# A change to a kernel

A Trainium2 kernel in raw Bass. Each change is traced through the code before it is run; then its result is given, and at the end why.

## The inputs

The reference program's inputs, by name, type and shape:

~~~text
L0_attn_x: float32 [4, 512, 256]
L0_attn_W_q: float32 [256, 256]
L0_attn_W_k: float32 [256, 256]
L0_attn_W_v: float32 [256, 256]
L0_attn_W_o: float32 [256, 256]
L0_ffn_Wr: float32 [256, 12]
L0_ffn_br: float32 [12]
L0_ffn_w1: float32 [12, 256, 640]
L0_ffn_b1: float32 [12, 640]
L0_ffn_w2: float32 [12, 640, 256]
L0_ffn_b2: float32 [12, 256]
L0_ffn_Wp1: float32 [256, 128]
L0_ffn_bp1: float32 [128]
L0_ffn_Wp2: float32 [128, 1]
L0_ffn_bp2: float32 [1]
L1_attn_kv_k: float32 [32, 128, 256]
L1_attn_kv_v: float32 [32, 128, 256]
L1_attn_Wq: float32 [256, 256]
L1_attn_Wo: float32 [256, 256]
L1_ffn_gate_w: float32 [8, 256]
L1_ffn_w_gate: float32 [8, 256, 176]
L1_ffn_w_up: float32 [8, 256, 176]
L1_ffn_w_down: float32 [8, 176, 256]
L1_ffn_shgate_w: float32 [256]
L1_ffn_shw_gate: float32 [256, 352]
L1_ffn_shw_up: float32 [256, 352]
L1_ffn_shw_down: float32 [352, 256]
~~~

## The kernel

This version passes the check below. Parts that the changes do not touch are left out, as marked.

~~~python
from contextlib import ExitStack
import concourse.bass as bass
from concourse import mybir
F32 = mybir.dt.float32
F32R = mybir.dt.float32r
BF16 = mybir.dt.bfloat16
F16 = mybir.dt.float16
U32 = mybir.dt.uint32
I32 = mybir.dt.int32
ACT = mybir.ActivationFunctionType
ALU = mybir.AluOpType
X = mybir.AxisListType.X
P = 128
D = 256
KD = D // P
NB = 4
S = 512
NT = NB * S // P
TB = S // P
EPS = 1e-5
E0, TOP0, I0 = 12, 3, 640
NI = I0 // P
PAIRS = TOP0 * NT
NBLK = (TOP0 * NB * S + E0 * (P - 1)) // P
HEADS, DH = 16, 16
KEYS = 4096
NKT = KEYS // P
HG = 4
NG = HEADS // HG
PARTS = 3
QP = 2
SIDE = 3
HALF = 64
ROWS = SIDE * DH + QP
Q_PART = [0, 0, 1]
K_PART = [0, 1, 0]
NP = HG // 2
# ... lines 38 to 44 left out
def build(nc, a, out):
    with ExitStack() as ctx:
        arrivals = ctx.enter_context(ExitStack())
        def sb(name, shape, dt=F32, stack=ctx, side=None):
            return stack.enter_context(nc.sbuf_tensor(name, shape, dt, side=side))
        def sem(name):
            return ctx.enter_context(nc.semaphore(name))
        ps = ctx.enter_context(nc.psum_tensor("banks", [P, 8, 512], F32))
        kparts = nc.dram_tensor("key_parts", [QP, D, KEYS], F32, kind="Internal").ap()
        qparts = nc.dram_tensor("query_parts", [QP, D, NB * S], F32, kind="Internal").ap()
        normed = nc.dram_tensor("normed_rows", [NB * S, D], F32, kind="Internal").ap()
        placed = nc.dram_tensor("expert_rows", [TOP0 * NB * S + NBLK * P, D], F32, kind="Internal").ap()
        x = sb("x", [P, NT, D])
        ident = sb("ident", [P, P])
        xn = sb("xn", [P, TB, D])
        xnT = sb("xnT", [P, KD, S])
        mhalf = sb("mhalf", [P, TB])
        acc = sb("acc", [P, NT, D])
# ... lines 63 to 65 left out
        ones = sb("ones", [P, P])
# ... lines 67 to 69 left out
        wqt = sb("wqt", [P, KD, D])
# ... lines 71 to 99 left out
            def wait(self):
                self.dve.wait_ge(step, self.n)
        def f32(t):
            return t.bitcast(F32)
# ... lines 104 to 107 left out
                self.meanvar = sb("meanvar" + tag, [P, TB, 2], F32, stack)
                self.vareps = sb("vareps" + tag, [P, TB], F32, stack)
                self.rstd = sb("rstd" + tag, [P, TB], F32, stack)
# ... lines 111 to 134 left out
        def norm_scalar(act, n, L):
            act.wait_ge(L.turned, n + 1)
            for k in range(KD):
                nc.scalar.copy(L.xnT[:, k, :], ps[:, L.bank + k, :]).then_inc(L.taken, 1)
# ... lines 139 to 147 left out
        main = Lane("", 0, xn, xnT, ctx, ctx)
# ... lines 149 to 182 left out
        with ExitStack() as l0:
# ... lines 184 to 206 left out
            def load_x(sp, h):
                tiles = slice(h * NT // 2, (h + 1) * NT // 2)
# ... lines 209 to 253 left out
            with ExitStack() as at:
# ... lines 255 to 279 left out
                with nc.Block() as block:
# ... lines 281 to 302 left out
                    def _(pe):
# ... lines 304 to 309 left out
                        def qkv(L, it):
                            B = L.bank
# ... lines 312 to 442 left out
                    def _(dve):
# ... lines 444 to 450 left out
                        def add_result(c, it):
                            L = lanes[c]
                            rows = rows_of(it, c)
# ... lines 454 to 871 left out
        with ExitStack() as l1:
            l1_used = []
            def l1_sems(names):
                made = [l1.enter_context(nc.semaphore(n)) for n in names.split()]
                l1_used.extend(made)
                return made
            kst = [sb(f"kst{i}", [P, NP, KEYS], F32R, l1) for i in range(2)]
            qst = [sb(f"qst{i}", [P, NP, S], F32R, l1) for i in range(NB)]
# ... lines 880 to 894 left out
            q_loaded = l1_sems(" ".join(f"q_loaded{i}" for i in range(NB)))
# ... lines 896 to 899 left out
            q_mm, q_taken, q_split, q_left, q_stored = l1_sems("q_mm q_taken q_split q_left q_stored")
            def load_ones(sp, i, done):
                for r in range(2):
                    row = r * HALF + SIDE * DH
                    sp.dma_start(f32(kst[i][row:row + QP]).rearrange("o h c -> o (h c)").rearrange("o (n c) -> o n c", c=P),
                                 ones[0:QP, :].unsqueeze(1).to_broadcast([QP, NP * KEYS // P, P])).then_inc(done, 16)
            def load_keys_in_turn(sp, i, g, done, before):
                n = before
                for r in range(2):
                    for s in range(SIDE):
                        sp.wait_ge(done, 16 * n)
                        src = kparts[K_PART[s]].rearrange("(q a r) c -> a r q c", a=2, r=DH)[r, :, g * NP:(g + 1) * NP, :]
                        sp.dma_start(f32(kst[i][r * HALF + s * DH:r * HALF + (s + 1) * DH]), src).then_inc(done, 16)
                        n += 1
                sp.wait_ge(done, 16 * n)
            def load_keys(sp, i, g, done, cols=slice(0, KEYS)):
                for r in range(2):
                    for s in range(SIDE):
                        src = kparts[K_PART[s]].rearrange("(q a r) c -> a r q c", a=2, r=DH)[r, :, g * NP:(g + 1) * NP, :]
                        sp.dma_start(f32(kst[i][r * HALF + s * DH:r * HALF + (s + 1) * DH, :, cols]), src[:, :, cols]).then_inc(done, 16)
            def load_values(sp, g, h):
# ... lines 921 to 927 stand in the diff
            def load_query_parts(sp, i, g):
                for r in range(2):
                    for s in range(SIDE):
                        src = qparts[Q_PART[s]].rearrange("(q a r) c -> a r q c", a=2, r=DH)[r, :, g * NP:(g + 1) * NP,
                                                                                            i * S:(i + 1) * S]
                        sp.dma_start(f32(qst[i][r * HALF + s * DH:r * HALF + (s + 1) * DH]), src).then_inc(q_loaded[i], 16)
            def load_zeros(sp, i):
                for r in range(2):
                    row = r * HALF + SIDE * DH
                    sp.dma_start(f32(qst[i][row:row + QP]).rearrange("o h s -> o (h s)").rearrange("o (n c) -> o n c", c=ZC),
                                 zeros[:].unsqueeze(1).to_broadcast([QP, NP * S // ZC, ZC])).then_inc(q_loaded[i], 16)
            def load_queries(sp, i, g):
                load_query_parts(sp, i, g)
                load_zeros(sp, i)
            def store_maxima(sp, H):
                sp.wait_ge(rows_ready, H + 1)
                sp.dma_start(maxima.rearrange("r s (n q j) -> q (r s n) j", q=4, j=32), mrows[:]).then_inc(rows_out, 16)
            def load_maxima(sp, H):
                sp.wait_ge(rows_out, 16 * (H + 1))
                B, h = divmod(H, NP)
                for r in range(2):
                    row = r * HALF + SIDE * DH
                    sp.dma_start(f32(qst[B % NB][row:row + QP, h, :]), maxima[r][:, h * S:(h + 1) * S]).then_inc(rows_in, 16)
            NU = TB * (KEYS // 512) * NP
            NH = NU // NP
            fold = maxp[:].rearrange("p r h t k -> p (r h t k)")[:, 0:2 * VR]
            def max_unit(u, i, keys, base):
                qt, kb, hp = u // 16, (u % 16) // 2, u % 2
                for r in range(2):
                    rows = slice(r * HALF, r * HALF + ROWS)
# ... lines 958 to 968 left out
            def max_total(H):
                return nc.vector.tensor_reduce(new_maxima(H), maxp[:, :, H % NP], X, ALU.max, negate=True)
# ... lines 971 to 973 left out
            def max_low(dve, H):
                dve.wait_ge(high_done, H + 1)
                nc.vector.tensor_tensor(new_parts(H, 1), new_maxima(H), f32(new_parts(H, 0)), ALU.subtract).then_inc(low_done, 1)
            def max_turned(dve, H):
                dve.wait_ge(low_done, H + 1)
# ... lines 979 to 984 stand in the diff
                rows_flat = TOP0 * TB * D
                spare_keys = f32(kst[1][:].rearrange("p h c -> p (h c)"))
                spare_probs = pring[:].rearrange("p n c -> p (n c)")
# ... lines 988 to 1016 stand in the diff
                    if k == KD - 1:
                        mm.then_inc(q_mm, 1)
                def take_queries(act, b):
                    for m in range(KD):
                        act.wait_ge(q_mm, KD * b + m + 1)
                        if m == 0:
                            act.wait_ge(q_stored, 16 * KD * b)
                        nc.scalar.copy(qsp[:, 0, m], ps[:, 2 + m, :]).then_inc(q_split, 1)
                        if b >= 2:
                            act.wait_ge(q_left, KD * (b - 1) + m + 1)
                        nc.scalar.copy(qf[:, m, :], ps[:, 2 + m, :]).then_inc(q_taken, 1)
                def leave(pool, b, m):
# ... lines 1029 to 1034 stand in the diff
                    sp.dma_start(qparts[:, m * P:(m + 1) * P, b * S:(b + 1) * S].rearrange("s p c -> p s c"),
                                 f32(qsp[:, :, m, :])).then_inc(q_stored, 16)
                with nc.Block() as block:
                    @block.sync
                    def _(sp):
# ... lines 1040 to 1042 left out
                        sp.wait_ge(zeros_set, 1)
                        load_zeros(sp, 0)
                        load_ones(sp, 0, keys_in0)
# ... lines 1046 to 1072 stand in the diff
                        for s in range(YO):
                            pool.wait_ge(y_out[s], 16 * len(range(s, NBLK, YO)))
                        nc.gpsimd.memset(zeros[:], 0.0).then_inc(zeros_set, 1)
                        nc.gpsimd.memset(pairs2[:], 1.0)
# ... lines 1077 to 1100 stand in the diff
                            return mm
                        def hidden_factor(n, c0, c1, bank):
                            pe.wait_ge(pooled_done, n + 1)
                            for m in range(KD):
                                mm = nc.tensor.matmul(ps[:, bank, 8:8 + c1 - c0], wp1[:, m, :], pooled[:, m, c0:c1],
                                                      start=(m == 0), stop=(m == KD - 1))
                            mm.then_inc(phi_mm, 1)
# ... lines 1108 to 1115 stand in the diff
                        norm_tensor(pe, 0, main)
                        pe.wait_ge(main.taken, KD)
                        for m in range(KD):
                            for k in range(KD):
                                query_piece(m, k)
                        for i in range(TB):
                            mm = pool_tokens(1, i, 6)
                        mm.then_inc(pooled_mm, 1)
# ... lines 1124 to 1131 stand in the diff
                                    turn_tile(pe, b, i, main)
# ... lines 1133 to 1145 stand in the diff
                                pe.wait_ge(phi_done, 2)
                            if u == TB * FEW // 512:
                                pe.wait_ge(keys_in1, 16 * 2 * SIDE)
                            max_unit(first_unit(u), 0, kst[0], 4 + 2 * (u % 2)).then_inc(max_mm, 1)
# ... lines 1150 to 1156 stand in the diff
                                    mm.then_inc(pooled_mm, 1)
                            if u == FAC_HIDDEN:
                                hidden_factor(2, 2, NB, POOLED_BANK)
                            if u == FAC_SUMMED:
                                summed_factor(2, 2, NB, POOLED_BANK)
                    @block.scalar
                    def _(act):
                        def exp_of(n, c0, c1):
                            act.wait_ge(phi_done, n + 1)
                            nc.scalar.activation(ephi[:, c0:c1], phi[:, c0:c1], ACT.Exp, scale=-1.0).then_inc(ephi_done, 1)
                        for s in block0_used:
                            act.sem_clear(s)
                        exp_of(0, 0, 1)
# ... lines 1170 to 1189 stand in the diff
                                                        ).then_inc(erows_done, 1)
                        def factor_step(i, n, c0, c1, bank):
                            g = slice(c0, c1)
                            if i == 0:
                                dve.wait_ge(pooled_mm, n + 1)
                                nc.vector.tensor_scalar(pooled[:, :, g], ps[:, bank:bank + KD, g], 1.0 / S, None, ALU.mult).then_inc(pooled_done, 1)
                            elif i == 1:
                                dve.wait_ge(phi_mm, 2 * n + 1)
                                ch(nc.vector.tensor_scalar(hp[:, g], ps[:, bank, 8:8 + c1 - c0], bp1[:, 0:1], 0.0, ALU.add, ALU.max))
                            elif i == 2:
                                ch.wait()
                                nc.vector.tensor_scalar(gp[:, g], hp[:, g], wp2[:, 0:1], None, ALU.mult).then_inc(gp_done, 1)
                            elif i == 3:
                                dve.wait_ge(phi_mm, 2 * n + 2)
                                nc.vector.tensor_scalar(phi[:, g], ps[:, bank, 16:16 + c1 - c0], bp2[:, 0:1], None, ALU.add).then_inc(phi_done, 1)
                            elif i == 4:
                                dve.wait_ge(ephi_done, n + 1)
# ... lines 1207 to 1213 left out
                            else:
                                ch.wait()
                                nc.vector.tensor_scalar(fac[:, g], fac[:, g], 1.0, None, ALU.add).then_inc(fac_done, 1)
# ... lines 1217 to 1219 left out
                        def residual(b, n):
                            tiles = slice(TB * b, TB * (b + 1))
                            dve.wait_ge(fac_done, n + 1)
                            ch(nc.vector.scalar_tensor_tensor(out=x[:, tiles, :], in0=acc[:, tiles, :], scalar=fac[:, b:b + 1],
                                                              in1=x[:, tiles, :], op0=ALU.mult, op1=ALU.add))
                            ch.wait()
                        def stats_of(b):
                            tiles = slice(TB * b, TB * (b + 1))
                            for t in range(TB):
                                nc.vector.bn_stats(main.stats[:, t, :], x[:, TB * b + t, :]).then_inc(main.stats_done, 1)
                            dve.wait_ge(main.stats_done, TB * (b + 1))
                            for t in range(TB):
                                nc.vector.bn_aggr(meanvar[:, TB * b + t, :], main.stats[:, t, :]).then_inc(main.aggr_done, 1)
# ... lines 1233 to 1238 stand in the diff
                        dve.wait_ge(main.rstd_done, 1)
                        for t in range(TB):
                            nc.vector.tensor_scalar(xn[:, t, :], x[:, t, :], meanvar[:, t, 0:1], rstd[:, t:t + 1],
                                                    ALU.subtract, ALU.mult).then_inc(main.norm_done, 1)
                        add_rows(1)
                        for m in range(KD):
                            dve.wait_ge(q_mm, m + 1)
                            nc.vector.tensor_copy(qsp[:, 0, m], ps[:, 2 + m, :]).then_inc(q_split, 1)
                            dve.wait_ge(q_split, m + 1)
                            nc.vector.tensor_tensor(qsp[:, 1, m], ps[:, 2 + m, :], f32(qsp[:, 0, m]), ALU.subtract).then_inc(q_left, 1)
                        factors(1, 1, 2, 6)
                        residual(1, 1)
                        stats_of(1)
                        for u in range(NH):
                            if u in ADD:
# ... lines 1254 to 1262 stand in the diff
                        dve.wait_ge(parts_set, 1)
                        max_total(0).then_inc(max_done, 1)
                        max_high(dve, 0)
                        max_low(dve, 0)
                        max_turned(dve, 0)
                        steps[0] = ch.n
                held0.close()
            wgu = sb("wgu", [P, KD, E1, 2, H1], F32, arrivals, "right")
# ... lines 1271 to 1276 stand in the diff
            STAGES = NP * BATCHES
            NM = NKT // 2
            def schedule():
                plan = [[] for _ in range(STAGES * NM)]
                for H in range(STAGES - 1):
                    begin, end = H * NM - (AHEAD if H else 0), (H + 1) * NM - AHEAD
# ... lines 1283 to 1288 stand in the diff
                return plan
            EARLY = 6
            plan = schedule()
            first = [("max", 1, u) for u in range(EARLY)]
            tail = [("turn_out", STAGES - 1, 0), ("turn_back", STAGES - 1, 0)]
            stage_in, score_mm, exp_done, value_mm, sums_taken, unit_mm, unit_taken, sums_in, rec_done, recs_out, spread_in, out_done, packed, late_in, odd_in, added, fold_made = \
                l1_sems("stage_in score_mm exp_done value_mm sums_taken unit_mm unit_taken sums_in rec_done recs_out spread_in "
# ... lines 1296 to 1303 left out
            def wait_unit(eng, n):
                eng.wait_ge(unit_taken, n + 1)
# ... lines 1306 to 1319 left out
            def pack(sp, H):
                B, h = divmod(H, NP)
                g, i = divmod(B, NB)
                sp.wait_ge(out_done, H + 1)
                for j in range(2):
                    row = (g % 2) * HG * DH + (2 * h + j) * DH
                    sp.dma_start(aT[row:row + DH, i, g // 2, :], osb[VR * j:VR * j + DH, :]).then_inc(packed, 16)
            def load_key_part(sp, n, g):
                r, s = divmod(n, SIDE)
                src = kparts[K_PART[s]].rearrange("(q a r) c -> a r q c", a=2, r=DH)[r, :, g * NP:(g + 1) * NP, :]
                sp.dma_start(f32(kst[g % 2][r * HALF + s * DH:r * HALF + (s + 1) * DH]), src).then_inc(stage_in, 16)
            def halves(G):
                ev = plan[G]
                return ev[:(len(ev) + 1) // 2], ev[(len(ev) + 1) // 2:]
            with nc.Block() as block:
                @block.sync
                def _(sp):
                    for H in range(STAGES):
                        B, h = divmod(H, NP)
# ... lines 1339 to 1353 stand in the diff
                                sp.dma_start(wgate[:], a["gateT"].rearrange("(k p) e -> p k e", p=P)).then_inc(gate_in, 16)
                                for k in range(KD):
                                    for f, w in enumerate(("wg", "wu")):
                                        sp.dma_start(wgu[:, k, :, f, :], a[w][k * P:(k + 1) * P, 0:E1 * H1].rearrange("p (e h) -> p e h", e=E1)
# ... lines 1358 to 1362 left out
                        if g + 1 < NG:
                            if H - NP * NB * g < 2 * SIDE:
                                load_key_part(sp, H - NP * NB * g, g + 1)
                            if h == 0:
                                if g and i == 0:
                                    sp.wait_ge(value_mm, NKT * B)
# ... lines 1369 to 1372 left out
                        if H + 1 < STAGES:
                            store_maxima(sp, H + 1)
                            load_maxima(sp, H + 1)
                            sp.wait_ge(rows_in, 16 * 2 * (H + 2))
                        if g + 1 < NG and i < NB - 1 and h == 1:
                            sp.wait_ge(score_mm, NKT * HG * (B + 1))
                            load_queries(sp, i, g + 1)
                    for b in range(2, NB - 1):
                        store_rows(sp, b, NB)
                    sp.wait_ge(rows1_out, 16 * (NB - 1))
# ... lines 1383 to 1389 stand in the diff
                            norm_pool(pool, NB + 1, main)
                        pool.wait_ge(added, H + 1)
                        pool.wait_ge(spread_in, 16 * 2 * (H + 1))
                        nc.gpsimd.tensor_tensor(osb[0:2 * VR], osb[0:2 * VR], bc[:], ALU.mult).then_inc(out_done, 1)
                        if H == STAGES - 3:
                            norm_pool(pool, NB, main)
                    norm_pool(pool, NB + 2, main)
                @block.tensor
                def _(pe):
                    units = 0
                    def scores(H, m, j):
                        B, h = divmod(H, NP)
# ... lines 1402 to 1411 left out
                        rows = slice((j % 2) * HALF, (j % 2) * HALF + ROWS)
                        nc.tensor.matmul(ps[:, score_bank(n), :], kst[g % 2][rows, h, kt * P:(kt + 1) * P], qst[i][rows, h, :],
                                         start=True, stop=True).then_inc(score_mm, 1)
                    def values(G, half):
                        H, m = divmod(G, NM)
                        B, h = divmod(H, NP)
# ... lines 1418 to 1431 left out
                    def front_products(pe, b, n, bank):
                        if n in (2, 4):
                            wait_unit(pe, units - 1)
                        if n in (0, 1):
                            if n == 0:
                                pe.wait_ge(packed, 16 * HG * (BATCHES - NB + b + 1))
# ... lines 1438 to 1441 left out
                        elif n in (2, 3):
                            pe.wait_ge(main.norm_done, TB * (NB + b + 1))
                            for t in range(TB):
                                mm = nc.tensor.transpose(ps[:, bank, t * P:(t + 1) * P], xn[:, t, (n - 2) * P:(n - 1) * P], ident[:])
                        else:
                            pe.wait_ge(gate_in, 16)
# ... lines 1448 to 1453 stand in the diff
                        if units >= 2:
                            wait_unit(pe, units - 2)
                        if units >= LAST_UNIT:
                            wait_unit(pe, units - 1)
                        if kind == "max":
# ... lines 1459 to 1468 stand in the diff
                            pe.wait_ge(sums_taken, i + 1)
                            pe.wait_ge(fold_made, 1)
                            for t in range(TB):
                                mm = nc.tensor.matmul(ps[:, base, t * 2 * VR:(t + 1) * 2 * VR], osb[:, t * P:(t + 1) * P], fold,
                                                      start=True, stop=True)
                        else:
                            for t in range(TB):
                                mm = nc.tensor.transpose(ps[:, base, t * P:(t + 1) * P], outT[:, t * P:(t + 1) * P], ident[:])
# ... lines 1477 to 1510 left out
                def _(act):
                    for G in range(STAGES * NM):
# ... lines 1513 to 1518 left out
                        for j in range(HG):
# ... lines 1520 to 1523 left out
                            nc.scalar.activation(pring[:, n % (2 * HG), :], ps[:, score_bank(n), :], ACT.Exp,
                                                 scale=float(DH) ** -0.5).then_inc(exp_done, 1)
                    act.wait_ge(value_mm, NM * STAGES)
# ... lines 1527 to 1529 left out
                def _(dve):
                    ch = Chain(dve, steps[0])
                    units = 0
                    def unit(kind, i, u):
                        nonlocal units
                        base = unit_bank(units)
                        dve.wait_ge(unit_mm, units + 1)
                        if kind == "max":
                            max_reduce(NP * u + i % NP, i, base).then_inc(unit_taken, 1)
                            if u == NH - 1:
                                wait_unit(dve, units)
                                max_total(i).then_inc(max_done, 1)
# ... lines 1542 to 1547 stand in the diff
                            view = ps[:, base, 0:TB * 2 * VR].rearrange("p (t h c) -> p t h c", t=TB, h=2)
                            ch(nc.vector.reciprocal(orec[:], view[:, :, :, DH]))
                            ch.wait()
                            dst = outT[:].rearrange("p (t q h d) -> p t q h d", t=TB, q=2, h=HG)[:, :, (NG - 1) % 2, HG - 2:HG]
                            for t in range(TB):
                                w = nc.vector.tensor_tensor(dst[:, t], view[:, t, :, 0:DH],
                                                            orec[:, t, :].unsqueeze(2).to_broadcast([P, 2, DH]), ALU.mult)
                            w.then_inc(unit_taken, 1)
                        else:
# ... lines 1557 to 1562 stand in the diff
                    def front_results(b, n, bank):
                        rows = lambda t: x[:, TB * b + t, :]
                        if n in (2, 3):
                            nc.vector.tensor_copy(xT1[b][:, n % 2, :], ps[:, bank, :]).then_inc(unit_taken, 1)
                        elif n in (0, 1):
                            t = TB * b + 2 * n
                            nc.vector.tensor_tensor(x[:, t:t + 2, :].rearrange("p t d -> p (t d)"),
                                                    x[:, t:t + 2, :].rearrange("p t d -> p (t d)"), ps[:, bank, :],
                                                    ALU.add).then_inc(unit_taken, 1)
                            if n == 1:
                                wait_unit(dve, units)
                                norm_stats(dve, NB + b, rows, main)
                                dve.wait_ge(main.rstd_done, NB + b + 1)
                                if b:
                                    dve.wait_ge(rows1_out, 16 * b)
                                for t in range(TB):
                                    nc.vector.tensor_scalar(xn[:, t, :], rows(t), main.meanvar[:, t, 0:1], main.rstd[:, t:t + 1],
                                                            ALU.subtract, ALU.mult).then_inc(main.norm_done, 1)
# ... lines 1581 to 1596 left out
        with ExitStack() as l3:
# ... lines 1598 to 1667 left out
            with nc.Block() as block:
                @block.sync
                def _(sp):
# ... lines 1671 to 1676 left out
                    for b in range(NB):
                        for k in range(TOP1):
                            r0 = k * NB * S + b * S
# ... lines 1680 to 2075 left out
~~~

## The check

Each version is built for the chip and then run in the instruction-level simulator with its race detector on. The run must end, and the outputs must be finite and agree with the reference within bounds. A version can fail by a data race, a semaphore race, a deadlock, NaN or inf, wrong values, a read of memory that it has not written, or a refusal by the build. The simulator fills memory that was never written with NaN and refuses most reads of bytes that still belong to an earlier tile. The race detector takes semaphore waits and drains, with what follows from them, as order. Queue order serves between TensorE's matmuls and transposes, except in the row-tile case below; on another engine it does not order a compute instruction's write after an earlier compute instruction's read, whatever the distance. It also counts as data races, when nothing orders them, two engines on one PSUM bank and 32-partition quadrant, reads included; two matmuls from different row tiles of one tiling mode into one bank and quadrant; and two Pool instructions in which different Q7 cores both read or both write the same 16 partitions, the cores being counted from each operand's start partition. A wait on an engine's compute instruction covers its earlier compute instructions. Most reads of SBUF or PSUM bytes last written under another tensor's name are refused, padding included.

## Change 1, to the kernel above

~~~diff
--- before.py
+++ after.py
@@ -921,7 +921,7 @@
                 c = (g * HG + h) * DH
                 sp.dma_start(vcur[g % 2][:, :, h, 0:DH], a["v"].rearrange("(t p) d -> p t d", p=P)[:, :, c:c + DH]
                              ).then_inc(v_loaded[g % 2], 16)
-            ZC = 64
+            ZC = 32
             zeros = sb("zeros", [QP, ZC], F32, l1)
             zeros_set, = l1_sems("zeros_set")
             Q_DMAS = 2 * (SIDE + 1)
@@ -979,6 +979,22 @@
                 if H:
                     dve.wait_ge(rows_out, 16 * H)
                 nc.vector.transpose(mrows[:], f32(mparts[:]).rearrange("p r s n -> p (r s n)")).then_inc(rows_ready, 1)
+            meanvar = sb("meanvar4", [P, NT, 2], F32, l1)
+            vareps = sb("vareps4", [P, NT], F32, l1)
+            rstd = vareps
+            def pow_of(pool, b):
+                tiles = slice(TB * b, TB * (b + 1))
+                pool.wait_ge(main.var_done, b + 1)
+                nc.gpsimd.tensor_tensor(rstd[:, tiles], vareps[:, tiles], mhalf[:], ALU.pow).then_inc(main.rstd_done, 1)
+            def apply_of(pool, b):
+                pool.wait_ge(main.rstd_done, b + 1)
+                if b == 1:
+                    pool.wait_ge(main.turned, 1)
+                elif b == 3:
+                    pool.wait_ge(q_split, KD * 2 + 1)
+                for t in range(TB * b, TB * (b + 1)):
+                    nc.gpsimd.tensor_scalar(xn[:, t - TB * b, :], x[:, t, :], meanvar[:, t, 0:1], rstd[:, t:t + 1],
+                                            ALU.subtract, ALU.mult).then_inc(main.norm_done, 1)
             with ExitStack() as qs:
                 qf = sb("qf", [P, KD, S], F32, qs)
                 qsp = sb("qsp", [P, QP, KD, S], F32R, qs)
@@ -988,29 +1004,28 @@
                 last_rows = sb("last_rows", [P, rows_flat], F32, qs)
                 sums_flat = [spare_keys[:, 0:rows_flat], spare_keys[:, rows_flat:2 * rows_flat], spare_probs[:, 0:rows_flat], last_rows[:]]
                 expert_sums = [f.rearrange("p (k t d) -> p k t d", k=TOP0, t=TB) for f in sums_flat]
-                meanvar = sb("meanvar4", [P, NT, 2], F32, qs)
-                vareps = sb("vareps4", [P, NT], F32, qs)
-                rstd = sb("rstd4", [P, NT], F32, qs)
                 pooled = sb("pooled", [P, KD, NB], F32, qs)
                 hp, gp, ephi, phi = (sb(n, [P, NB], F32, qs) for n in ("hp", "gp", "ephi", "phi"))
                 erows_in = l1_sems(" ".join(f"erows_in{c}" for c in range(NB)))
-                erows_done, parts_set, pooled_mm, pooled_done, gp_done, phi_done, phi_mm, ephi_done, fac_done = l1_sems(
-                    "erows_done parts_set pooled_mm pooled_done gp_done phi_done phi_mm ephi_done fac_done")
+                q_direct = l1_sems(" ".join(f"q_direct{h}" for h in range(NP)))
+                first_in = l1_sems(" ".join(f"first_in{k}" for k in range(TOP0)))
+                bias_summed, rows_added, pool_add, erows_done, parts_set, pooled_mm, pooled_done, gp_done, phi_done, phi_mm, ephi_done, fac_done = l1_sems(
+                    "bias_summed rows_added pool_add erows_done parts_set pooled_mm pooled_done gp_done phi_done phi_mm ephi_done fac_done")
                 keys_in1, = l1_sems("keys_in1")
                 FEW = KEYS // 4
-                ADD = {1: 2, 3: 3}
-                POOLED, POOLED_BANK = {2: (2, 0), 3: (2, 2), 5: (3, 0), 6: (3, 2)}, 2
-                FAC_HIDDEN, FAC_SUMMED = 8, 10
-                FACTOR = {7: 0, 9: 1, 10: 2, 12: 3, 13: 4, 14: 5, 15: 6, 16: 7}
-                LATE = {17: 2, 18: 3}
-                PIECE = {u0 + i if i < TB else u1 + i - TB: (b, i) for b, u0, u1 in ((1, 4, 13), (2, 20, 25), (3, 29, NH + 1))
-                         for i in range(TB + KD * KD)}
+                ADD = {1: 2}
+                POOLED, POOLED_BANK = {14: (2, 0), 15: (2, 2), 16: (3, 0), 17: (3, 2)}, 0
+                FAC_HIDDEN, FAC_SUMMED = 19, 21
+                FACTOR = {18: 0, 20: 1, 21: 2, 23: 3, 24: 4, 25: 5, 26: 6, 27: 7}
+                RESIDUAL = {28: 2, 30: 3}
+                PIECE = {u0 + i if i < TB else u1 + i - TB: (b, i) for b, u0, u1 in ((1, 5, 10),) for i in range(TB + KD * KD)}
                 def first_unit(n):
                     return 16 * (n % TB) + 2 * (n // TB)
                 def load_sums(sp, c):
                     for k in range(TOP0):
                         r0 = k * NB * S + c * S
-                        sp.dma_start(expert_sums[c][:, k], placed[r0:r0 + S].rearrange("(t p) d -> p t d", p=P)).then_inc(erows_in[c], 16)
+                        sp.dma_start(expert_sums[c][:, k], placed[r0:r0 + S].rearrange("(t p) d -> p t d", p=P)
+                                     ).then_inc(erows_in[c] if c else first_in[k], 16)
                 def query_piece(m, k):
                     mm = nc.tensor.matmul(ps[:, 2 + m, :], wqt[:, k, m * P:(m + 1) * P], xnT[:, k, :],
                                           start=(k == 0), stop=(k == KD - 1))
@@ -1029,6 +1044,11 @@
                     pool.wait_ge(q_split, KD * b + m + 1)
                     pool.wait_ge(q_taken, KD * (b - 1) + m + 1)
                     nc.gpsimd.tensor_tensor(qsp[:, 1, m], qf[:, m], f32(qsp[:, 0, m]), ALU.subtract).then_inc(q_left, 1)
+                def place_queries(sp, h, s):
+                    for r in range(2):
+                        head = 2 * h + r
+                        sp.dma_start(f32(qst[0][r * HALF + s * DH:r * HALF + (s + 1) * DH, h, :]),
+                                     f32(qsp[head * DH:(head + 1) * DH, Q_PART[s], 0, :])).then_inc(q_direct[h], 16)
                 def store_half(sp, b, m):
                     sp.wait_ge(q_split, KD * b + m + 1)
                     sp.wait_ge(q_left, KD * b + m + 1)
@@ -1046,27 +1066,29 @@
                         load_keys(sp, 0, 0, keys_in0, slice(0, FEW))
                         for c in range(1, NB):
                             load_sums(sp, c)
+                        sp.wait_ge(q_split, 1)
+                        for s in range(2):
+                            place_queries(sp, 0, s)
+                        sp.wait_ge(q_left, 1)
+                        place_queries(sp, 0, 2)
+                        load_keys(sp, 0, 0, keys_in1, slice(FEW, KEYS))
+                        for s in range(SIDE):
+                            place_queries(sp, 1, s)
                         store_half(sp, 0, 0)
-                        sp.wait_ge(q_stored, 16)
-                        load_query_parts(sp, 0, 0)
-                        load_keys(sp, 0, 0, keys_in1, slice(FEW, KEYS))
                         store_half(sp, 0, 1)
-                        for b in range(1, NB):
-                            if b == NB - 1:
-                                store_maxima(sp, 0)
-                                load_maxima(sp, 0)
-                            store_half(sp, b, 0)
-                            if b < NB - 1:
-                                sp.wait_ge(q_stored, 16 * (KD * b + 1))
-                                load_queries(sp, b, 0)
-                            store_half(sp, b, 1)
-                            if b == 1:
-                                for h in range(HG):
-                                    load_values(sp, 0, h)
+                        store_half(sp, 1, 0)
+                        sp.wait_ge(q_stored, 16 * (KD + 1))
+                        load_queries(sp, 1, 0)
+                        store_half(sp, 1, 1)
+                        for h in range(HG):
+                            load_values(sp, 0, h)
+                        store_maxima(sp, 0)
+                        load_maxima(sp, 0)
                         sp.wait_ge(rows_in, 16 * 2)
-                        sp.wait_ge(q_stored, 16 * KD * NB)
-                        for b in range(1, NB - 1):
-                            sp.wait_ge(q_loaded[b], 16 * Q_DMAS)
+                        sp.wait_ge(q_stored, 16 * KD * 2)
+                        for h in range(NP):
+                            sp.wait_ge(q_direct[h], 16 * 2 * SIDE)
+                        sp.wait_ge(q_loaded[1], 16 * Q_DMAS)
                         sp.wait_ge(v_loaded[0], 16 * HG)
                     @block.gpsimd
                     def _(pool):
@@ -1077,24 +1099,25 @@
                         nc.gpsimd.memset(f32(mparts[:].rearrange("p r s n -> p (r s n)")), 0.0).then_inc(parts_set, 1)
                         for i in range(2):
                             nc.gpsimd.memset(vcur[i][:, :, :, DH], 1.0)
-                        def pow_of(b):
-                            tiles = slice(TB * b, TB * (b + 1))
-                            pool.wait_ge(main.var_done, b + 1)
-                            nc.gpsimd.tensor_tensor(rstd[:, tiles], vareps[:, tiles], mhalf[:], ALU.pow).then_inc(main.rstd_done, 1)
-                        pow_of(0)
-                        for b in range(1, NB):
-                            pow_of(b)
-                            pool.wait_ge(main.rstd_done, b + 1)
-                            pool.wait_ge(main.turned, b)
-                            for t in range(TB * b, TB * (b + 1)):
-                                nc.gpsimd.tensor_scalar(xn[:, t - TB * b, :], x[:, t, :], meanvar[:, t, 0:1], rstd[:, t:t + 1],
-                                                        ALU.subtract, ALU.mult).then_inc(main.norm_done, 1)
-                            for m in range(KD):
-                                leave(pool, b, m)
+                        pow_of(pool, 0)
+                        pow_of(pool, 1)
+                        apply_of(pool, 1)
+                        tiles = slice(TB * 3, TB * 4)
+                        pool.wait_ge(erows_in[3], 16 * TOP0)
+                        for k in range(TOP0):
+                            if k:
+                                pool.wait_ge(pool_add, k)
+                            w = nc.gpsimd.tensor_tensor(acc[:, tiles, :], acc[:, tiles, :], expert_sums[3][:, k], ALU.add)
+                            w.then_inc(pool_add if k < TOP0 - 1 else rows_added, 1)
+                        for m in range(KD):
+                            leave(pool, 1, m)
                     @block.tensor
                     def _(pe):
                         def pool_tokens(c, i, bank):
-                            pe.wait_ge(erows_done, TB * c + i + 1)
+                            if c == NB - 1:
+                                pe.wait_ge(rows_added, 1)
+                            else:
+                                pe.wait_ge(erows_done, TB * (c - 1) + i + 1)
                             for m in range(KD):
                                 mm = nc.tensor.matmul(ps[:, bank + m, c:c + 1], acc[:, TB * c + i, m * P:(m + 1) * P],
                                                       ones[:, 0:1], start=(i == 0), stop=(i == TB - 1))
@@ -1108,8 +1131,16 @@
                         def summed_factor(n, c0, c1, bank):
                             pe.wait_ge(gp_done, n + 1)
                             nc.tensor.matmul(ps[:, bank, 16:16 + c1 - c0], ones[:], gp[:, c0:c1], start=True, stop=True).then_inc(phi_mm, 1)
-                        for i in range(TB):
-                            mm = pool_tokens(0, i, 2)
+                        for k in range(-1, TOP0):
+                            if k >= 0:
+                                pe.wait_ge(first_in[k], 16)
+                            for i in range(TB):
+                                rows = acc[:, i] if k < 0 else expert_sums[0][:, k, i]
+                                for m in range(KD):
+                                    mm = nc.tensor.matmul(ps[:, 2 + m, 0:1], rows[:, m * P:(m + 1) * P], ones[:, 0:1],
+                                                          start=(k < 0 and i == 0), stop=(k == TOP0 - 1 and i == TB - 1))
+                            if k < 0:
+                                mm.then_inc(bias_summed, 1)
                         mm.then_inc(pooled_mm, 1)
                         hidden_factor(0, 0, 1, 2)
                         summed_factor(0, 0, 1, 2)
@@ -1124,8 +1155,9 @@
                         hidden_factor(1, 1, 2, 6)
                         summed_factor(1, 1, 2, 6)
                         pe.wait_ge(keys_in0, 16 * (2 * SIDE + 2))
-                        pe.wait_ge(q_loaded[0], 16 * Q_DMAS)
-                        for u in range(NH + 5):
+                        pe.wait_ge(q_loaded[0], 16 * 2)
+                        pe.wait_ge(q_direct[0], 16 * 2 * SIDE)
+                        for u in range(NH):
                             if u in PIECE:
                                 b, i = PIECE[u]
                                 if i < TB:
@@ -1133,13 +1165,8 @@
                                 else:
                                     if i == TB:
                                         pe.wait_ge(main.taken, KD * (b + 1))
-                                        if b == 1:
-                                            pe.wait_ge(phi_done, 3)
-                                        else:
-                                            pe.wait_ge(q_taken, KD * (b - 1))
+                                        pe.wait_ge(q_left, KD)
                                     query_piece((i - TB) // KD, (i - TB) % KD)
-                            if u >= NH:
-                                continue
                             if u >= 2:
                                 pe.wait_ge(max_taken, u - 1)
                             elif u == 1:
@@ -1150,7 +1177,7 @@
                             if u in POOLED:
                                 c, i0 = POOLED[u]
                                 if (c, i0) == (2, 0):
-                                    pe.wait_ge(q_left, KD)
+                                    pe.wait_ge(main.taken, 2 * KD)
                                 for i in range(i0, i0 + 2):
                                     mm = pool_tokens(c, i, POOLED_BANK)
                                 if (c, i0) == (NB - 1, 2):
@@ -1170,20 +1197,28 @@
                         norm_scalar(act, 0, main)
                         exp_of(1, 1, 2)
                         norm_scalar(act, 1, main)
+                        for h in range(NP):
+                            act.wait_ge(q_direct[h], 16 * 2 * SIDE)
+                        take_queries(act, 1)
                         exp_of(2, 2, NB)
-                        take_queries(act, 1)
-                        for b in range(2, NB):
-                            norm_scalar(act, b, main)
-                            take_queries(act, b)
                     @block.vector
                     def _(dve):
                         ch = Chain(dve, steps[0])
                         def add_rows(c):
                             tiles = slice(TB * c, TB * (c + 1))
-                            dve.wait_ge(erows_in[c], 16 * TOP0)
+                            if c:
+                                dve.wait_ge(erows_in[c], 16 * TOP0)
                             for k in range(TOP0 - 1):
+                                if c == 0:
+                                    dve.wait_ge(first_in[k], 16)
+                                    if k == 0:
+                                        dve.wait_ge(bias_summed, 1)
                                 ch(nc.vector.tensor_tensor(acc[:, tiles, :], acc[:, tiles, :], expert_sums[c][:, k], ALU.add))
                                 ch.wait()
+                            if c == 0:
+                                dve.wait_ge(first_in[TOP0 - 1], 16)
+                                ch(nc.vector.tensor_tensor(acc[:, tiles, :], acc[:, tiles, :], expert_sums[c][:, TOP0 - 1], ALU.add))
+                                return
                             for i in range(TB):
                                 t = TB * c + i
                                 nc.vector.tensor_tensor(acc[:, t, :], acc[:, t, :], expert_sums[c][:, TOP0 - 1, i], ALU.add
@@ -1233,6 +1268,7 @@
                             dve.wait_ge(main.aggr_done, TB * (b + 1))
                             nc.vector.tensor_scalar(vareps[:, tiles], meanvar[:, tiles, 1], EPS, None, ALU.add).then_inc(main.var_done, 1)
                         add_rows(0)
+                        ch.wait()
                         factors(0, 0, 1, 2)
                         residual(0, 0)
                         stats_of(0)
@@ -1254,9 +1290,9 @@
                                 add_rows(ADD[u])
                             if u in FACTOR:
                                 factor_step(FACTOR[u], 2, 2, NB, POOLED_BANK)
-                            if u in LATE:
-                                residual(LATE[u], 2)
-                                stats_of(LATE[u])
+                            if u in RESIDUAL:
+                                residual(RESIDUAL[u], 2)
+                                stats_of(RESIDUAL[u])
                             dve.wait_ge(max_mm, u + 1)
                             max_reduce(first_unit(u), 0, 4 + 2 * (u % 2)).then_inc(max_taken, 1)
                         dve.wait_ge(max_taken, NH)
@@ -1271,6 +1307,9 @@
             wsgu = sb("wsgu", [P, KD, 2, HS1], F32, arrivals, "right")
             wsd = sb("wsd", [P, SC, D], F32, arrivals, "right")
             aT = acc[:].rearrange("p t d -> p (t d)").rearrange("p (b k s) -> p b k s", b=NB, k=KD)
+            late_q = wgu[:].rearrange("p k e f h -> p (k e f h)")[:, 0:QP * KD * S].bitcast(F32R).rearrange("p (q k s) -> p q k s", q=QP, k=KD)
+            LATE = {2: 1, 3: 3}
+            LATE_AT = [1, 3, 6, 9]
             FRONTS = [[11, 12, 14, 15, 16], [17, 18, 20, 21, 22], [23, 24, 27, 28, 29]]
             AHEAD = 4
             BATCHES = NG * NB
@@ -1283,6 +1322,9 @@
                     done = 0 if H else EARLY
                     for u in range(done, NH):
                         plan[begin + (u - done) * (end - begin) // (NH - done)].append(("max", H + 1, u))
+                for c, H in LATE.items():
+                    for n, m in enumerate(LATE_AT):
+                        plan[H * NM + m].append(("late", c, n))
                 for b, kts in enumerate(FRONTS):
                     for n, kt in enumerate(kts):
                         plan[(BATCHES - 1) * NKT + kt].append(("front", b, n))
@@ -1339,15 +1381,24 @@
                         g, i = divmod(B, NB)
                         if H == STAGES - 1:
                             store_rows(sp, 0, NB)
+                        c = {LATE[c] + 1: c for c in LATE}.get(H, 0)
+                        if c:
+                            for m in range(KD):
+                                sp.wait_ge(q_left, KD * c + m + 1)
+                                sp.dma_start(qparts[:, m * P:(m + 1) * P, c * S:(c + 1) * S].rearrange("s p c -> p s c"),
+                                             f32(late_q[:, :, m, :])).then_inc(q_stored, 16)
                         if H:
                             fold_tiles(sp, H - 1)
                             fold_sums(sp, H - 1)
+                        if c:
+                            sp.wait_ge(q_stored, 16 * KD * (c + 1))
+                            load_queries(sp, c, 0)
                         if H == STAGES - 1:
                             store_rows(sp, 1, NB)
                         if H == NP * NB * g:
                             if g:
                                 sp.wait_ge(score_mm, NKT * HG * B)
-                            load_queries(sp, NB - 1, g)
+                                load_queries(sp, NB - 1, g)
                             if g == 0:
                                 load_ones(sp, 1, stage_in)
                             if g == NG - 1:
@@ -1383,7 +1434,12 @@
                     sp.wait_ge(late_in, 16 * (4 * KD + 2))
                 @block.gpsimd
                 def _(pool):
+                    pow_of(pool, 2)
+                    apply_of(pool, 2)
                     for H in range(STAGES - 1):
+                        if H == LATE[3] - 1:
+                            pow_of(pool, 3)
+                            apply_of(pool, 3)
                         pool.wait_ge(odd_in, 16 * (H + 1))
                         nc.gpsimd.tensor_tensor(osb[0:2 * VR], osb[0:2 * VR], odd[:], ALU.add).then_inc(added, 1)
                         if H == STAGES - 2:
@@ -1448,6 +1504,19 @@
                             for t in range(TB):
                                 mm = router(bank, b, t)
                         return mm
+                    def late_products(c, n, bank):
+                        if n < KD:
+                            pe.wait_ge(main.norm_done, TB * (c + 1))
+                            for t in range(TB):
+                                mm = nc.tensor.transpose(ps[:, bank, t * P:(t + 1) * P], xn[:, t, n * P:(n + 1) * P], ident[:])
+                            turned_at[c] = units
+                        else:
+                            wait_unit(pe, turned_at[c])
+                            for k in range(KD):
+                                mm = nc.tensor.matmul(ps[:, bank, :], wqt[:, k, (n - KD) * P:(n - KD + 1) * P], xnT[:, k, :],
+                                                      start=(k == 0), stop=(k == KD - 1))
+                        return mm
+                    turned_at = {}
                     def unit(kind, i, u):
                         nonlocal units
                         base = unit_bank(units)
@@ -1459,10 +1528,12 @@
                             B, h = divmod(i, NP)
                             g = B // NB
                             if u == 0 and h == 0:
-                                pe.wait_ge(q_loaded[B % NB], 16 * Q_DMAS * (g + 1))
+                                pe.wait_ge(q_loaded[B % NB], 16 * (Q_DMAS * (g + 1) - (0 if B % NB else 2 * SIDE)))
                                 if B % NB == 0:
                                     pe.wait_ge(stage_in, 16 * (2 * SIDE * g + 2))
                             mm = max_unit(NP * u + h, B % NB, kst[g % 2], base)
+                        elif kind == "late":
+                            mm = late_products(i, u, base)
                         elif kind == "front":
                             mm = front_products(pe, i, u, base)
                         elif kind == "turn_out":
@@ -1542,6 +1613,8 @@
                                 max_high(dve, i)
                                 max_low(dve, i)
                                 max_turned(dve, i)
+                        elif kind == "late":
+                            late_results(i, u, base)
                         elif kind == "front":
                             front_results(i, u, base)
                         elif kind == "turn_out":
@@ -1557,6 +1630,19 @@
                             rows = slice((NG - 1) % 2 * HG * DH + 2 * DH, (NG - 1) % 2 * HG * DH + HG * DH)
                             nc.vector.tensor_copy(aT[rows, NB - 1, (NG - 1) // 2, :], ps[rows, base, :]).then_inc(unit_taken, 1)
                         units += 1
+                    def late_results(c, n, bank):
+                        m = n % KD
+                        if n < KD:
+                            nc.vector.tensor_copy(xnT[:, m, :], ps[:, bank, :]).then_inc(unit_taken, 1)
+                        else:
+                            if c == 3 and m == 0:
+                                dve.wait_ge(q_stored, 16 * KD * 3)
+                            nc.vector.tensor_copy(late_q[:, 0, m], ps[:, bank, :]).then_inc(q_split, 1)
+                            dve.wait_ge(q_split, KD * c + m + 1)
+                            nc.vector.tensor_tensor(late_q[:, 1, m], ps[:, bank, :], f32(late_q[:, 0, m]), ALU.subtract
+                                                    ).then_inc(q_left, 1)
+                            dve.wait_ge(q_left, KD * c + m + 1)
+                            nc.vector.engine_nop().then_inc(unit_taken, 1)
                     def reciprocals(H):
                         dve.wait_ge(sums_in, 16 * 2 * (H + 1))
                         nc.vector.reciprocal(sums[:], sums[:]).then_inc(rec_done, 1)
~~~

### Trace

1. Hunks in order.
 - ZC goes from 64 to 32, so `zeros` is [2,32].
 - `meanvar4` and `vareps4` move to l1, `rstd` aliases `vareps`, and `pow_of`/`apply_of` are hoisted.
 - Semaphores are added: `q_direct` x2, `first_in` x3, `bias_summed`, `rows_added`, `pool_add`. The tables ADD, POOLED, FACTOR, RESIDUAL and PIECE change.
 - `place_queries` copies qsp to qst[0] directly. The sync queue stores only b=0 and 1 in block 1.
 - Pool adds rows of block 3. PE sums block 0 from parts, in banks 2 and 3. Pooling for c=2,3 moves to banks 0 and 1.
 - ACT and DVE follow. `late_q` is a view of `wgu`, "late" units are planned for c=2,3, and loads and waits follow them.

2. ZC: 1024/32 = 32 repeats, and `NP * S // ZC` = 32 matches. The tensor persists in l1, so the block-2 loads can read it. In block 2 the l1 set gains 128+64 bytes for meanvar and vareps and loses 128 for zeros, so 64 bytes net; block 1 shrinks. The total cannot be formed from the printed lines.

3. In-place pow: `rstd[:, tiles] = vareps[:, tiles] ** mhalf`, gated by `var_done`. DVE writes other tiles later. DVE reads rstd for b=0 after `rstd_done` 1. Tile sets are disjoint, so nothing overlaps.

4. Block 0 sum on PE: k=-1 reads acc tiles 0..3 (start at i=0), then k=0..2 reads expert_sums[0] after `first_in[k]`, stopping at k=2, i=3. Groups for m=0 and 1 lie in separate banks 2 and 3, so neither start clears the other's bits. Does DVE overwrite acc under PE? `dve.wait_ge(bias_summed, 1)` stands before the k=0 add. DVE's last add goes through `ch`, and `ch.wait()` follows before `factors(0,...)`. `erows_done` now counts only c=1 and c=2: waits `TB*(c-1)+i+1` give 1..4 and 5..8. These match.

5. Pool's block 3: it waits `erows_in[3]` 48, three in-place adds are chained by `pool_add` 1 and 2, and the last raises `rows_added`. PE's `pool_tokens(3,...)` waits `rows_added`. DVE's residual(3) reads acc after `fac_done` 3, which descends from that product.

6. Direct queries: group 0 is heads 0..3, partitions 0..63 of m=0. `place_queries` uses `head = 2*h + r`, the same pairing as "(q a r)". Parts 0,0,1: s=0,1 after q_split 1, s=2 after q_left 1. Each h has 6 DMAs, 96, as waited. Can ACT overwrite qsp for b=1 too early? It waits both `q_direct` at 96 and `q_stored` at 32. Pool's `leave(1,m)` waits q_split 3+m, which ACT raises only after those waits. Ordered.

7. Can Pool's q_left stand in for DVE's? PE's b=1 pieces wait `q_left, KD`, and Pool needs ACT's q_split 3, which needs q_mm 3. So the first two increments are DVE's.

8. PE loop in block 1: u=5..8 transposes b=1 into banks 0,1; u=10..13 multiplies into 2,3 after taken 4 and q_left 2. POOLED runs at u=14..17 in banks 0,1 after `main.taken` 2*KD, so ACT has finished reading. Column 2's group closes at u=15 before column 3 starts at u=16, so clearing bank bits cuts no open sum.

9. Factor chain: PE finishes pooling after max unit 17, and DVE step 0 runs at 18. PE's hidden at 19 needs pooled_done 3; DVE step 1 at 20 needs phi_mm 5. PE's summed product at 21 needs gp_done from DVE step 2, issued before its max_reduce 21. DVE step 3 at 23, step 4 at 24. ACT reaches `exp_of(2,...)` only after `take_queries(act, 1)`, which needs q_mm 4 from PE u=13. No cycle arises. Residuals at 28 and 30 come before NH=32.

10. Sync queue: q_stored is 16, 32, 48 after b=1 m=0; the wait `16*(KD+1)` = 48 fits. Maxima for H=0 follow; DVE's `max_turned(0)` at its end needs nothing from sync after that point. The closing wait of 64 matches four stores.

11. q_loaded[0]: load_zeros gives 32, PE waits 32. In block 2, g=0: 16*(8-6) = 32; g=1: 160 = 32+128. For i=3, the g=0 load moves to H=4 and later ones keep `if g:`. Counts agree.

12. Pool at block 2: `apply_of(2)` overwrites xn, whose last readers were in block 1. `apply_of(3)` at H=2 waits q_split 5: 2 from DVE, 2 from ACT, the fifth from late c=2 n=2, whose product follows PE's transposes of c=2. WAR closed. norm_done reaches 12, then 16, matching `TB*(c+1)`, and the fronts' counts of 20 and up still hold.

13. Late units: c=2 at stage 1, m=1,3,6,9. PE transposes two pieces into one bank each (4*128 = 512 columns). `turned_at[c]` ends at the n=1 unit; products wait that unit's `unit_taken`, so both xnT halves are written. c=3's xnT writes wait its own unit_mm, after c=2's products in TensorE order.

14. `late_q` results: copy raises q_split to KD*c+m+1, waited before the subtract; q_left is waited before `engine_nop` raises unit_taken, so the PSUM reads finish before the bank is reused. For c=3, `q_stored` 96 is waited: four stores plus two, exactly. The DMA's reads are done.

15. Is wgu's weight load racing late_q? Sync waited q_left 8 and q_stored 128 in iteration H=4. The weight load stands later on the same queue, after `if g == NG - 1:`. Writer and reader share the name wgu.

16. Sync at H=2: q_left 6 comes from stage 1 m=9, then fold(1), then `load_queries(2,0)`. The max units for stage 4 begin at G=44, stage 2 m=12, and wait q_loaded[2]. The waits inside fold(1) are left out. c=3 repeats this at G=76. The printed lines do not settle it.

17. Removed increments: `main.turned` now ends block 1 at 2 rather than 4, and `main.taken` at 4 rather than 8. Printed block-2 lines use norm_done, unit_mm and unit_taken instead. Later users, if any, are left out.

18. Every printed count and ownership closes. The riskiest new access is xn's overwrite for c=3, closed by `pool.wait_ge(q_split, KD * 2 + 1)`. Residual risks are a deadlock through step 16 or 17 and the unsummed space. The forecast is a pass.

Verdict before the run: it passes the check (chance of passing: 66 in 100).

### Result

The version passed the check. It also gave the right result on a Trainium2 chip.

## Why change 1 passed

A near version failed with a semaphore race:

~~~text
SemaphoreRace: SP (I-9134) increments semaphore 254:q_direct from 96 to 112 and is not ordered after PE (I-9286)'s wait for it >= 96, which can be met by SP (I-9121) (incremented it to 16), SP (I-9122) (incremented it to 32), SP (I-9123) (incremented it to 48), SP (I-9124) (incremented it to 64), SP (I-9126) (incremented it to 80), SP (I-9127) (incremented it to 96) and also by SP (I-9122) (incremented it to 32), SP (I-9123) (incremented it to 48), SP (I-9124) (incremented it to 64), SP (I-9126) (incremented it to 80), SP (I-9127) (incremented it to 96) and this update: on hardware the wait may pass after either.
~~~

From that version to this one:

~~~diff
--- before.py
+++ after.py
@@ -1008,7 +1008,8 @@
                 hp, gp, ephi, phi = (sb(n, [P, NB], F32, qs) for n in ("hp", "gp", "ephi", "phi"))
                 erows_in = l1_sems(" ".join(f"erows_in{c}" for c in range(NB)))
+                q_direct = l1_sems(" ".join(f"q_direct{h}" for h in range(NP)))
                 first_in = l1_sems(" ".join(f"first_in{k}" for k in range(TOP0)))
-                bias_summed, q_direct, rows_added, pool_add, erows_done, parts_set, pooled_mm, pooled_done, gp_done, phi_done, phi_mm, ephi_done, fac_done = l1_sems(
-                    "bias_summed q_direct rows_added pool_add erows_done parts_set pooled_mm pooled_done gp_done phi_done phi_mm ephi_done fac_done")
+                bias_summed, rows_added, pool_add, erows_done, parts_set, pooled_mm, pooled_done, gp_done, phi_done, phi_mm, ephi_done, fac_done = l1_sems(
+                    "bias_summed rows_added pool_add erows_done parts_set pooled_mm pooled_done gp_done phi_done phi_mm ephi_done fac_done")
                 keys_in1, = l1_sems("keys_in1")
                 FEW = KEYS // 4
@@ -1048,5 +1049,5 @@
                         head = 2 * h + r
                         sp.dma_start(f32(qst[0][r * HALF + s * DH:r * HALF + (s + 1) * DH, h, :]),
-                                     f32(qsp[head * DH:(head + 1) * DH, Q_PART[s], 0, :])).then_inc(q_direct, 16)
+                                     f32(qsp[head * DH:(head + 1) * DH, Q_PART[s], 0, :])).then_inc(q_direct[h], 16)
                 def store_half(sp, b, m):
                     sp.wait_ge(q_split, KD * b + m + 1)
@@ -1086,5 +1087,6 @@
                         sp.wait_ge(rows_in, 16 * 2)
                         sp.wait_ge(q_stored, 16 * KD * 2)
-                        sp.wait_ge(q_direct, 16 * 4 * SIDE)
+                        for h in range(NP):
+                            sp.wait_ge(q_direct[h], 16 * 2 * SIDE)
                         sp.wait_ge(q_loaded[1], 16 * Q_DMAS)
                         sp.wait_ge(v_loaded[0], 16 * HG)
@@ -1155,5 +1157,5 @@
                         pe.wait_ge(keys_in0, 16 * (2 * SIDE + 2))
                         pe.wait_ge(q_loaded[0], 16 * 2)
-                        pe.wait_ge(q_direct, 16 * 2 * SIDE)
+                        pe.wait_ge(q_direct[0], 16 * 2 * SIDE)
                         for u in range(NH):
                             if u in PIECE:
@@ -1196,5 +1198,6 @@
                         exp_of(1, 1, 2)
                         norm_scalar(act, 1, main)
-                        act.wait_ge(q_direct, 16 * 4 * SIDE)
+                        for h in range(NP):
+                            act.wait_ge(q_direct[h], 16 * 2 * SIDE)
                         take_queries(act, 1)
                         exp_of(2, 2, NB)
~~~

The most breakable place is PE's wait for the directly placed queries. SP issues `place_queries(sp, 0, ...)` for the three parts, then the keys, then `place_queries(sp, 1, s)`, and never waits for the first six copies to complete before issuing the later six. PE must start its max units when the h=0 half of `qst[0]` has landed; `first_unit` is always even, so those units read only h=0.

In the near version all twelve copies raised one `q_direct`, and PE waited for 96. The message says that wait can be met by the six updates I-9121 to I-9124, I-9126 and I-9127, or with I-9134 (96 to 112) in place of I-9121. I-9134 is likely the first h=1 copy.

The Trainium skill's DMA page gives the same rule: when DMAs in flight share a semaphore, a later one's completions can fill an earlier one's count, so a slot that is waited for while later ones, issued without waiting for it to complete, may be in flight needs its own.

Here `.then_inc(q_direct[h], 16)` gives each half its own semaphore. Only six increments ever reach `q_direct[0]`, so `pe.wait_ge(q_direct[0], 16 * 2 * SIDE)`, which is 96, needs all six. ACT and the closing SP wait test both halves at 96. The near version on a chip: not run; this version was right there.

The trace in hindsight. The forecast was right. Step 6 decided it with "Each h has 6 DMAs, 96, as waited", which is the full total per semaphore. It never asked whether another copy's completion could stand in for one of the six, so the protection was counted rather than argued, and step 18 named `xn` as the riskiest access instead. Recounted: `q_loaded[0]` 32 then 160, `q_stored` 48, 64, 96 and 128, and G=44 and 76 all hold. Step 16 rested on the left-out waits inside fold(1), step 17 on left-out later users, and step 2 left the space total open. The pass settles that no deadlock or space refusal follows from these.

To carry over. When a change splits a DMA load so that a consumer may start on its first part, check that the awaited semaphore receives only that part's increments, or that later copies are issued only after the wait's count is complete.
